# DLRM tower: embedding lookups, pairwise feature products and a three-layer MLP

A Trainium2 kernel in raw Bass, and a series of changes to it. Each change is traced through the code, then its result is given.

Eight small tables are looked up by one-hot matmuls on a high and a low part of each table, while two side tables and sixteen mixed tables are fetched by indirect gathers on Pool into `side_sb` and `mixed_sb`. The Tensor engine transposes the gathered rows group by group, and Vector or Scalar copies each group into `turned`, beside the dense features and the lookup results. For each quad of four samples `multiply` forms the feature products in PSUM, `keep` copies them into `products`, and the stores write each sample's own products to `products_dram`. `pairs` is loaded back from there in four parts, one per tile of 128 samples, and three matmul layers follow, with Vector and Scalar taking alternate outputs. Every hand-over between engines is ordered by an explicit semaphore count, and Tensor, Vector and Scalar follow the one step list `PLAN`.

## The inputs

The reference program's inputs, by name, type and shape:

~~~text
r_bottom_output: float32 [512, 128]
ids: int32 [512, 26]
tbl_0: float32 [1000, 128]
tbl_1: float32 [1250, 128]
tbl_2: float32 [125000, 128]
tbl_3: float32 [12500, 128]
tbl_4: float32 [12500, 128]
tbl_5: float32 [1000, 128]
tbl_6: float32 [1000, 128]
tbl_7: float32 [12500, 128]
tbl_8: float32 [12500, 128]
tbl_9: float32 [1250, 128]
tbl_10: float32 [12500, 128]
tbl_11: float32 [1250, 128]
tbl_12: float32 [12500, 128]
tbl_13: float32 [1250, 128]
tbl_14: float32 [1250, 128]
tbl_15: float32 [1250, 128]
tbl_16: float32 [1000, 128]
tbl_17: float32 [1000, 128]
tbl_18: float32 [1250, 128]
tbl_19: float32 [1250, 128]
tbl_20: float32 [12500, 128]
tbl_21: float32 [1000, 128]
tbl_22: float32 [1250, 128]
tbl_23: float32 [1250, 128]
tbl_24: float32 [12500, 128]
tbl_25: float32 [1250, 128]
W_top1: float32 [479, 512]
b_top1: float32 [512]
W_top2: float32 [512, 256]
b_top2: float32 [256]
W_top3: float32 [256, 1]
~~~

## The kernel

This version passes the check below.

~~~python
from contextlib import ExitStack
import numpy as np
import concourse.bass as bass
from concourse import mybir
F32 = mybir.dt.float32
F32R = mybir.dt.float32r
I32 = mybir.dt.int32
ALU = mybir.AluOpType
ACT = mybir.ActivationFunctionType
P = 128
BATCH = 512
TILES = BATCH // P
ROWS_OF = [1000, 1250, 125000, 12500, 12500, 1000, 1000, 12500, 12500, 1250, 12500, 1250, 12500,
           1250, 1250, 1250, 1000, 1000, 1250, 1250, 12500, 1000, 1250, 1250, 12500, 1250]
TABLES = len(ROWS_OF)
FEATURES = TABLES + 1
SLOTS = 28
QUAD = 4
QUADS = P // QUAD
MIXED_PER_SAMPLE = 16
SIDES = 2
BY_SIZE = sorted(range(TABLES), key=lambda f: ROWS_OF[f])
LOOKUP = BY_SIZE[:TABLES - MIXED_PER_SAMPLE - SIDES]
SIDE = BY_SIZE[len(LOOKUP):len(LOOKUP) + SIDES]
MIXED = BY_SIZE[len(LOOKUP) + SIDES:]
SLOT_TABLES = [None] + SIDE + LOOKUP + MIXED
FIRST_LOOKUP = 1 + SIDES
FIRST_MIXED = FIRST_LOOKUP + len(LOOKUP)
TABLE_PARTS, WIDE_PARTS = 125, 112
CHUNKS_OF = [ROWS_OF[f] // TABLE_PARTS for f in LOOKUP]
MOST_CHUNKS = max(CHUNKS_OF)
CHUNK_KINDS = sorted(set(CHUNKS_OF))
FIRST_CHUNK = [sum(CHUNKS_OF[:i]) for i in range(len(LOOKUP) + 1)]
RAW_RING = 3
SCALAR_CHUNKS_OF = [1] * len(LOOKUP)
SCALAR_CHUNKS = max(SCALAR_CHUNKS_OF)
VECTOR_CHUNKS_OF = [c - s for c, s in zip(CHUNKS_OF, SCALAR_CHUNKS_OF)]
FIRST_SCALAR = [sum(SCALAR_CHUNKS_OF[:i]) for i in range(len(LOOKUP) + 1)]
FIRST_VECTOR = [sum(VECTOR_CHUNKS_OF[:i]) for i in range(len(LOOKUP) + 1)]
FIRST_START = 1 + len(CHUNK_KINDS)
ONE_HOT_RING = 4
BANK = 512
GATHER_QUADS = P // MIXED_PER_SAMPLE // QUAD
GATHERS = BATCH // QUAD // GATHER_QUADS
TILE_GATHERS = GATHERS // TILES
FULL = 4
GATHERS_OF = [FULL] * (GATHERS // FULL - 1) + [3, 1]
BLOCKS = len(GATHERS_OF)
FIRST_GATHER = [sum(GATHERS_OF[:b]) for b in range(BLOCKS + 1)]
PAIR = 2
HALVES = QUAD // PAIR
HALF_START = 64
HALF_END = HALF_START + PAIR * SLOTS
QUAD_COLUMNS = 64
SPAN = 13
OTHERS = FEATURES - 1
ROWS = SLOTS * OTHERS
PARTS = [(0, 4), (4, 8), (8, 12), (12, 17)]
EARLY_PARTS = 2
LATE_BLOCK = 9
LATE_ORDER = "ot m ot m oo m to to m oo to m o to m t o t m m oo"
HIDDEN1, HIDDEN2 = 512, 256
OUTS1, OUTS2 = HIDDEN1 // P, HIDDEN2 // P
OUTS = OUTS1 + OUTS2 + 1
PER_CHUNK = 4
SPARE = P - PER_CHUNK * OTHERS
PAIR_LOADS = [(0, OTHERS * i, i, OTHERS, 3, PER_CHUNK, FEATURES) for i in range(PER_CHUNK)]
PAIR_LOADS += [(0, PER_CHUNK * OTHERS, SPAN - 1, SPARE, 1, 0, FEATURES),
               (1, PER_CHUNK * OTHERS, SPAN - 1 + SPARE * FEATURES, OTHERS - SPARE, 1, 0, FEATURES),
               (2, PER_CHUNK * OTHERS, SPAN, SPAN, 1, 0, 1)]
LAST_PART = len(PARTS) - 1
POOL_STORES, POOL_LOADS = [QUAD - 1], PAIR_LOADS[-2:]
CHUNK_ROWS = [P, PER_CHUNK * OTHERS + OTHERS - SPARE, PER_CHUNK * OTHERS + SPAN]
PAIR_CHUNKS = len(CHUNK_ROWS)
CHUNK_START = [sum(CHUNK_ROWS[:c]) for c in range(PAIR_CHUNKS + 1)]
PAIRS = CHUNK_START[-1]
TURN_BANKS, PRODUCT_BANKS, LAYER_BANKS = [0, 1], [2, 3, 4, 5], [6, 7]
def tile_of(b):
    return FIRST_GATHER[b] // TILE_GATHERS
def quads_of(b):
    first = FIRST_GATHER[b] - tile_of(b) * TILE_GATHERS
    return slice(first * GATHER_QUADS, (first + GATHERS_OF[b]) * GATHER_QUADS)
GROUPS = []
for tile in range(TILES):
    GROUPS.append(("side", tile))
    GROUPS += [("block", b) for b in range(BLOCKS) if tile_of(b) == tile]
def group_of(b):
    return GROUPS.index(("block", b))
def plan():
    steps, turned = [], 0
    def turn_up_to(n):
        nonlocal turned
        while turned <= min(n, len(GROUPS) - 1):
            steps.append(("turn", turned))
            turned += 1
    for i in range(len(LOOKUP)):
        steps.append(("lookup", i))
        if i >= 2:
            turn_up_to(i - 2)
    turn_up_to(len(LOOKUP) - 2)
    for b in range(LATE_BLOCK):
        turn_up_to(group_of(b + 1))
        steps.append(("multiply", b))
    late = {"t": ("turn", turned), "m": ("multiply", LATE_BLOCK), "o": ("output", 0)}
    for letter in LATE_ORDER.replace(" ", ""):
        steps.append(late[letter])
        late[letter] = (late[letter][0], late[letter][1] + 1)
    assert [n for _, n in late.values()] == [len(GROUPS), BLOCKS, EARLY_PARTS * OUTS]
    steps += [("layers", p) for p in range(EARLY_PARTS, len(PARTS))]
    return steps
PLAN = plan()
LAST_LOOKUP = PLAN.index(("lookup", len(LOOKUP) - 1))
COPIER = [1 if PLAN.index(("turn", n)) <= LAST_LOOKUP else n % 2 for n in range(len(GROUPS))]
def copies(n):
    return COPIER[:n + 1].count(COPIER[n])
def kept_by(which, blocks):
    return (blocks + 1 - which) // 2
def layer_turns(n):
    return n // 2 + 1
def bank_of(n):
    part, k = divmod(n, OUTS)
    if part < EARLY_PARTS:
        return LAYER_BANKS[n % 2]
    return (PRODUCT_BANKS + LAYER_BANKS + TURN_BANKS)[k]
def bank_user(n):
    return max((m for m in range(n) if bank_of(m) == bank_of(n)), default=None)
def columns_of(p):
    first, end = PARTS[p]
    return slice(*(FIRST_GATHER[b] * GATHER_QUADS * QUAD for b in (first, end)))
def width(p):
    return columns_of(p).stop - columns_of(p).start
def tile_and_quads(p):
    first, end = PARTS[p]
    return tile_of(first), slice(quads_of(first).start, quads_of(end - 1).stop)
def hardware_stores(p):
    return [j for j in range(QUAD) if p < LAST_PART or j not in POOL_STORES]
def sync_loads(p):
    return [load for load in PAIR_LOADS if p < LAST_PART or load not in POOL_LOADS]
def pair_order():
    number = {}
    for f in range(FEATURES):
        for g in range(f + 1, FEATURES):
            number[f, g] = len(number)
    feature = [0] + [f + 1 for f in SLOT_TABLES[1:]]
    order = np.zeros(PAIRS, np.int64)
    for chunk, part, row, rows, chunks, chunk_step, step in PAIR_LOADS:
        for c in range(chunks):
            for r in range(rows):
                f, g = divmod(row + c * chunk_step + r * step, OTHERS)
                f, g = feature[f], feature[g + 1]
                order[CHUNK_START[chunk + c] + part + r] = number[min(f, g), max(f, g)]
    assert sorted(order) == list(range(len(number)))
    return order
def dlrm_tower(nc, dense, side_ids, side_tables, lookup_ids, lookup_tables, mixed_ids, mixed_table, starts,
               w1, b1, w2, b2, w3, out):
    with ExitStack() as ctx:
        def sb(name, shape, dt=F32):
            return ctx.enter_context(nc.sbuf_tensor(name, shape, dt))
        def psum(name, shape):
            return ctx.enter_context(nc.psum_tensor(name, shape, F32))
        def sem(name):
            return ctx.enter_context(nc.semaphore(name))
        starts_sb = sb("starts_sb", [P, FIRST_START + FIRST_SCALAR[-1]])
        mixed_ids_sb = sb("mixed_ids_sb", [P, GATHERS], I32)
        mixed_rows_sb = sb("mixed_rows_sb", [P, GATHERS], I32)
        side_ids_sb = sb("side_ids_sb", [P, TILES, SIDES], I32)
        lookup_ids_sb = sb("lookup_ids_sb", [P, RAW_RING, BATCH], I32)
        identity = sb("identity", [P, P])
        side_sb = sb("side_sb", [P, TILES, SIDES, P])
        mixed_sb = sb("mixed_sb", [P, GATHERS, P])
        raw = sb("raw", [P, RAW_RING, MOST_CHUNKS, P])
        high = sb("high", [P, 2, MOST_CHUNKS, P], F32R)
        low = sb("low", [P, 2, MOST_CHUNKS, P], F32R)
        one_hot = sb("one_hot", [P, ONE_HOT_RING, BATCH], F32R)
        scalar_one_hot = sb("scalar_one_hot", [P, 2, SCALAR_CHUNKS, BATCH], F32R)
        distance = sb("distance", [P, BATCH])
        turned = sb("turned", [P, TILES, QUADS, QUAD, SLOTS])
        dense_turned = sb("dense_turned", [P, BATCH])
        products = sb("products", [HALF_END, 2, PAIR, OTHERS, QUADS])
        pairs = sb("pairs", [P, PAIR_CHUNKS, BATCH])
        w1_sb = sb("w1_sb", [P, PAIR_CHUNKS + 1, HIDDEN1])
        w2_sb = sb("w2_sb", [P, OUTS1, HIDDEN2])
        w3_sb = sb("w3_sb", [P, OUTS2])
        b1_sb = sb("b1_sb", [P, OUTS1])
        b2_sb = sb("b2_sb", [P, OUTS2])
        hidden1 = sb("hidden1", [P, OUTS1, P])
        hidden2 = sb("hidden2", [P, OUTS2, P])
        y_sb = sb("y_sb", [1, BATCH])
        products_dram = nc.dram_tensor("products_dram", (ROWS * BATCH,), F32, kind="Internal").ap()
        banks = psum("banks", [P, 8, BANK])
        turn_ps = banks[:, TURN_BANKS[0]:TURN_BANKS[-1] + 1, :].rearrange("p b (k d) -> p b k d", k=QUAD)
        product_ps = banks[:, PRODUCT_BANKS[0]:PRODUCT_BANKS[-1] + 1, :].rearrange(
            "p b (k d) -> p b k d", d=QUAD_COLUMNS)
        lookup_ps = banks[:, LAYER_BANKS[0]:LAYER_BANKS[-1] + 1, :]
        starts_in, mixed_ids_in, side_ids_in = sem("starts_in"), sem("mixed_ids_in"), sem("side_ids_in")
        lookup_ids_in = [sem(f"lookup_ids_in_{i}") for i in range(len(LOOKUP))]
        table_in = [sem(f"table_in_{i}") for i in range(len(LOOKUP))]
        dense_in, dense_spread, w1_in, w2_in, small_in = sem("dense_in"), sem("dense_spread"), sem("w1_in"), sem("w2_in"), sem("small_in")
        ones_set, identity_set, padding_set = sem("ones_set"), sem("identity_set"), sem("padding_set")
        mixed_rows_set = sem("mixed_rows_set")
        side_gathered = [sem(f"side_gathered_{t}") for t in range(TILES)]
        mixed_gathered = [sem(f"mixed_gathered_{b}") for b in range(BLOCKS)]
        high_set, low_set = sem("high_set"), sem("low_set")
        one_hot_set, scalar_one_hot_set, distance_set = sem("one_hot_set"), sem("scalar_one_hot_set"), sem("distance_set")
        chunk_used = sem("chunk_used")
        lookup_copied = sem("lookup_copied")
        group_turned = sem("group_turned")
        copied = [sem("copied_by_vector"), sem("copied_by_scalar")]
        block_multiplied = sem("block_multiplied")
        kept = [sem("kept_by_vector"), sem("kept_by_scalar")]
        stored = [sem(f"stored_{p}") for p in range(len(PARTS))]
        pairs_in = [sem(f"pairs_in_{p}") for p in range(len(PARTS))]
        stored_by_pool, pairs_in_by_pool = sem("stored_by_pool"), sem("pairs_in_by_pool")
        layer_done = sem("layer_done")
        layer_taken = [sem("layer_taken_by_vector"), sem("layer_taken_by_scalar")]
        y_stored = sem("y_stored")
        block = ctx.enter_context(nc.Block())
        def sample_rows(j):
            first = j // PAIR * HALF_START + j % PAIR * SLOTS
            return slice(first, first + SLOTS)
        def store_part(eng, p, samples, signal):
            for k, keeper in enumerate(kept):
                eng.wait_ge(keeper, kept_by(k, PARTS[p][1]))
            t, quads = tile_and_quads(p)
            n = quads.stop - quads.start
            start = ROWS * columns_of(p).start
            for j in samples:
                eng.dma_start(
                    bass.AP(products_dram.tensor, start + j * n,
                            [[OTHERS * width(p), SLOTS], [width(p), OTHERS], [1, n]]),
                    products[sample_rows(j), t % 2, j % PAIR, :, quads]).then_inc(signal, 16)
        def load_part(eng, p, loads, signal):
            eng.wait_ge(stored[p], 16 * len(hardware_stores(p)))
            if p == LAST_PART:
                eng.wait_ge(stored_by_pool, 16 * len(POOL_STORES))
            start = ROWS * columns_of(p).start
            for chunk, part, row, rows, chunks, chunk_step, step in loads:
                eng.dma_start(pairs[part:part + rows, chunk:chunk + chunks, columns_of(p)],
                              bass.AP(products_dram.tensor, start + row * width(p),
                                      [[step * width(p), rows], [chunk_step * width(p), chunks], [1, width(p)]])
                              ).then_inc(signal, 16)
        @block.gpsimd
        def _(pool):
            pool.memset(identity[:], 1.0).then_inc(ones_set, 1)
            pool.wait_ge(ones_set, 1)
            pool.affine_select(out=identity[:], in_=identity[:], compare_op=ALU.is_equal, fill=0.0, base=0,
                               pattern=[[-1, P]], channel_multiplier=1).then_inc(identity_set, 1)
            for t in range(TILES):
                if t == 0:
                    pool.wait_ge(side_ids_in, 16)
                for i in range(SIDES):
                    pool.indirect_dma_start(
                        side_sb[:, t, i, :], None, side_tables[i],
                        bass.IndirectOffsetOnAxis(ap=side_ids_sb[:, t, i:i + 1], axis=0),
                    ).then_inc(side_gathered[t], 16)
                if t == 0:
                    pool.wait_ge(mixed_rows_set, 1)
                for b in [b for b in range(BLOCKS) if tile_of(b) == t]:
                    for n in range(FIRST_GATHER[b], FIRST_GATHER[b + 1]):
                        pool.indirect_dma_start(
                            mixed_sb[:, n, :], None, mixed_table,
                            bass.IndirectOffsetOnAxis(ap=mixed_rows_sb[:, n:n + 1], axis=0),
                        ).then_inc(mixed_gathered[b], 16)
                        pool.engine_nop()
            store_part(pool, LAST_PART, POOL_STORES, stored_by_pool)
            load_part(pool, LAST_PART, POOL_LOADS, pairs_in_by_pool)
        @block.sync
        def _(sp):
            def load_table(i):
                for first, end in ((0, WIDE_PARTS), (WIDE_PARTS, TABLE_PARTS)):
                    sp.dma_start(raw[first:end, i % RAW_RING, 0:CHUNKS_OF[i], :].rearrange("p c d -> p (c d)"),
                                 lookup_tables[i].rearrange("(p c) d -> p (c d)", p=TABLE_PARTS)[first:end, :]
                                 ).then_inc(table_in[i], 16)
            def load_lookup_ids(i):
                sp.dma_start(lookup_ids_sb[:, i % RAW_RING, :], lookup_ids[i:i + 1, :].to_broadcast([P, BATCH])
                             ).then_inc(lookup_ids_in[i], 16)
            sp.dma_start(mixed_ids_sb[:], mixed_ids).then_inc(mixed_ids_in, 16)
            sp.dma_start(side_ids_sb[:].rearrange("p t i -> p (t i)"), side_ids).then_inc(side_ids_in, 16)
            load_table(0)
            load_lookup_ids(0)
            sp.dma_start(dense_turned[:], dense).then_inc(dense_in, 16)
            for i in range(1, RAW_RING):
                load_table(i)
                load_lookup_ids(i)
            for i in range(RAW_RING, len(LOOKUP)):
                sp.wait_ge(high_set, i - RAW_RING + 1)
                sp.wait_ge(low_set, i - RAW_RING + 1)
                load_table(i)
                sp.wait_ge(one_hot_set, FIRST_VECTOR[i - RAW_RING + 1])
                sp.wait_ge(distance_set, FIRST_SCALAR[i - RAW_RING + 1])
                load_lookup_ids(i)
            for c, rows in enumerate(CHUNK_ROWS + [P]):
                start = sum(CHUNK_ROWS[:c])
                sp.dma_start(w1_sb[0:rows, c, :], w1[start:start + rows, :]).then_inc(w1_in, 16)
            sp.dma_start(w2_sb[:], w2.rearrange("(c p) n -> p c n", p=P)).then_inc(w2_in, 16)
            sp.dma_start(w3_sb[:], w3).then_inc(small_in, 16)
            sp.dma_start(b1_sb[:], b1).then_inc(small_in, 16)
            sp.dma_start(b2_sb[:], b2).then_inc(small_in, 16)
            for p in range(len(PARTS)):
                if p < LAST_PART:
                    store_part(sp, p, hardware_stores(p), stored[p])
                load_part(sp, p, sync_loads(p), pairs_in[p])
            for which in range(2):
                n = len(PARTS) * OUTS - 1 - which
                sp.wait_ge(layer_taken[n % 2], layer_turns(n))
            sp.dma_start(out, y_sb[:]).then_inc(y_stored, 16)
            sp.wait_ge(y_stored, 16)
        @block.tensor
        def _(pe):
            def lookup(i):
                pe.wait_ge(high_set, i + 1)
                pe.wait_ge(low_set, i + 1)
                if i >= 2:
                    pe.wait_ge(lookup_copied, i - 1)
                for c in range(CHUNKS_OF[i]):
                    if c < VECTOR_CHUNKS_OF[i]:
                        n = FIRST_VECTOR[i] + c
                        pe.wait_ge(one_hot_set, n + 1)
                        columns = one_hot[0:TABLE_PARTS, n % ONE_HOT_RING, :]
                    else:
                        k = c - VECTOR_CHUNKS_OF[i]
                        pe.wait_ge(scalar_one_hot_set, FIRST_SCALAR[i] + k + 1)
                        columns = scalar_one_hot[0:TABLE_PARTS, i % 2, k, :]
                    pe.matmul(lookup_ps[:, i % 2, :], high[0:TABLE_PARTS, i % 2, c, :], columns,
                              start=(c == 0), stop=False)
                    last = pe.matmul(lookup_ps[:, i % 2, :], low[0:TABLE_PARTS, i % 2, c, :], columns,
                                     start=False, stop=(c == CHUNKS_OF[i] - 1))
                    last.then_inc(chunk_used, 1)
            def turn(n):
                kind, m = GROUPS[n]
                if kind == "side":
                    pe.wait_ge(side_gathered[m], 16 * SIDES)
                    sources = [side_sb[:, m, i, :] for i in range(SIDES)]
                else:
                    pe.wait_ge(mixed_gathered[m], 16 * GATHERS_OF[m])
                    sources = [mixed_sb[:, i, :] for i in range(FIRST_GATHER[m], FIRST_GATHER[m + 1])]
                if n >= 2:
                    pe.wait_ge(copied[COPIER[n - 2]], copies(n - 2))
                for k, source in enumerate(sources):
                    last = pe.transpose(turn_ps[:, n % 2, k, :], source, identity[:])
                last.then_inc(group_turned, 1)
            def multiply(b):
                t, quads = tile_of(b), quads_of(b)
                if b == 0:
                    pe.wait_ge(padding_set, 1)
                    pe.wait_ge(dense_spread, 1)
                    pe.wait_ge(lookup_copied, len(LOOKUP))
                if b == 0 or tile_of(b - 1) < t:
                    side = GROUPS.index(("side", t))
                    pe.wait_ge(copied[COPIER[side]], copies(side))
                pe.wait_ge(copied[COPIER[group_of(b)]], copies(group_of(b)))
                user = b - len(PRODUCT_BANKS)
                if user >= 0:
                    pe.wait_ge(kept[user % 2], kept_by(user % 2, user + 1))
                for k in range(quads.stop - quads.start):
                    q = quads.start + k
                    for h in range(HALVES):
                        samples = slice(h * PAIR, (h + 1) * PAIR)
                        rows = slice(h * HALF_START, h * HALF_START + PAIR * SLOTS)
                        last = pe.matmul(product_ps[rows, b % len(PRODUCT_BANKS), k, 0:PAIR * OTHERS],
                                         turned[:, t, q, samples, :].rearrange("p j f -> p (j f)"),
                                         turned[:, t, q, samples, 1:FEATURES], start=True, stop=True)
                last.then_inc(block_multiplied, 1)
            def out(n, rows=P):
                return banks[0:rows, bank_of(n), 0:width(n // OUTS)]
            def open_bank(n):
                if bank_user(n) is not None:
                    pe.wait_ge(layer_taken[bank_user(n) % 2], layer_turns(bank_user(n)))
                elif bank_of(n) in TURN_BANKS:
                    group = len(GROUPS) - 2 + (len(GROUPS) + bank_of(n)) % 2
                    pe.wait_ge(copied[COPIER[group]], copies(group))
                elif bank_of(n) in PRODUCT_BANKS:
                    for k, keeper in enumerate(kept):
                        pe.wait_ge(keeper, kept_by(k, BLOCKS))
            def await_taken(n):
                pe.wait_ge(layer_taken[n % 2], layer_turns(n))
            def await_pairs(p):
                pe.wait_ge(pairs_in[p], 16 * len(sync_loads(p)))
                if p == LAST_PART:
                    pe.wait_ge(pairs_in_by_pool, 16 * len(POOL_LOADS))
            def add_dense(n):
                p, h = divmod(n, OUTS)
                t, quads = tile_and_quads(p)
                samples = dense_turned[:, t * P:(t + 1) * P].rearrange("d (j q) -> d j q", j=QUAD)[:, :, quads]
                pe.matmul(out(n).rearrange("h (j q) -> h j q", j=QUAD), w1_sb[:, PAIR_CHUNKS, h * P:(h + 1) * P],
                          samples, start=True, stop=False)
            def add_pairs(n):
                p, h = divmod(n, OUTS)
                for c, rows in enumerate(CHUNK_ROWS):
                    last = pe.matmul(out(n), w1_sb[0:rows, c, h * P:(h + 1) * P], pairs[0:rows, c, columns_of(p)],
                                     start=False, stop=(c == PAIR_CHUNKS - 1))
                return last
            def add_hidden1(n, c):
                p, k = divmod(n, OUTS)
                h = k - OUTS1
                return pe.matmul(out(n), w2_sb[:, c, h * P:(h + 1) * P], hidden1[:, c, 0:width(p)],
                                 start=(c == 0), stop=(c == OUTS1 - 1))
            def y(n):
                p = n // OUTS
                for c in range(OUTS2):
                    await_taken(p * OUTS + OUTS1 + c)
                    last = pe.matmul(out(n, 1), w3_sb[:, c:c + 1], hidden2[:, c, 0:width(p)],
                                     start=(c == 0), stop=(c == OUTS2 - 1))
                return last
            def output(n):
                p, k = divmod(n, OUTS)
                open_bank(n)
                if k < OUTS1:
                    add_dense(n)
                    await_pairs(p)
                    last = add_pairs(n)
                elif k < OUTS1 + OUTS2:
                    for c in range(OUTS1):
                        await_taken(p * OUTS + c)
                        last = add_hidden1(n, c)
                else:
                    last = y(n)
                last.then_inc(layer_done, 1)
            def layers(p):
                first = p * OUTS
                for n in range(first, first + OUTS1):
                    open_bank(n)
                    add_dense(n)
                await_pairs(p)
                for n in range(first, first + OUTS1):
                    add_pairs(n).then_inc(layer_done, 1)
                for n in range(first + OUTS1, first + OUTS1 + OUTS2):
                    open_bank(n)
                    for c in range(OUTS1 - 1):
                        await_taken(first + c)
                        add_hidden1(n, c)
                await_taken(first + OUTS1 - 1)
                for n in range(first + OUTS1, first + OUTS1 + OUTS2):
                    add_hidden1(n, OUTS1 - 1).then_inc(layer_done, 1)
                open_bank(first + OUTS - 1)
                y(first + OUTS - 1).then_inc(layer_done, 1)
            pe.wait_ge(identity_set, 1)
            for bank in PRODUCT_BANKS:
                for k in range(BANK // P):
                    pe.matmul(banks[:, bank, k * P:(k + 1) * P], identity[:], identity[:], start=True, stop=True)
            for step, n in PLAN:
                if step == "lookup":
                    lookup(n)
                elif step == "turn":
                    turn(n)
                elif step == "multiply":
                    multiply(n)
                elif step == "output":
                    if n == 0:
                        pe.wait_ge(dense_in, 16)
                        pe.wait_ge(w1_in, 16 * (PAIR_CHUNKS + 1))
                        pe.wait_ge(w2_in, 16)
                        pe.wait_ge(small_in, 16 * 3)
                    output(n)
                else:
                    layers(n)
        def copy_group(copy, eng, which, n):
            if COPIER[n] != which:
                return
            kind, m = GROUPS[n]
            eng.wait_ge(group_turned, n + 1)
            if kind == "side":
                copy(turned[:, m, :, :, 1:FIRST_LOOKUP].rearrange("p q j f -> p f j q"),
                     turn_ps[:, n % 2, 0:SIDES, :].rearrange("p f (j q) -> p f j q", j=QUAD)
                     ).then_inc(copied[which], 1)
            else:
                copy(turned[:, tile_of(m), quads_of(m), :, FIRST_MIXED:FEATURES],
                     turn_ps[:, n % 2, 0:GATHERS_OF[m], :].rearrange("p i (q j f) -> p (i q) j f", q=GATHER_QUADS,
                                                                     j=QUAD)
                     ).then_inc(copied[which], 1)
        def keep(copy, eng, which, b):
            if b % 2 != which:
                return
            t = tile_of(b)
            eng.wait_ge(block_multiplied, b + 1)
            if t >= 2 and tile_of(b - 1) < t:
                eng.wait_ge(stored[t - 2], 16 * len(hardware_stores(t - 2)))
            quads = quads_of(b)
            copy(products[:, t % 2, :, :, quads].rearrange("p j g q -> p q (j g)"),
                 product_ps[0:HALF_END, b % len(PRODUCT_BANKS), 0:quads.stop - quads.start, 0:PAIR * OTHERS]
                 ).then_inc(kept[which], 1)
        def take_output(copy, relu, eng, which, n):
            if n % 2 != which:
                return
            p, k = divmod(n, OUTS)
            eng.wait_ge(layer_done, n + 1)
            source = banks[:, bank_of(n), 0:width(p)]
            if k < OUTS1:
                done = relu(hidden1[:, k, 0:width(p)], source, b1_sb[:, k:k + 1])
            elif k < OUTS1 + OUTS2:
                done = relu(hidden2[:, k - OUTS1, 0:width(p)], source, b2_sb[:, k - OUTS1:k - OUTS1 + 1])
            else:
                t, quads = tile_and_quads(p)
                done = copy(y_sb[:, t * P:(t + 1) * P].rearrange("o (j q) -> o j q", j=QUAD)[:, :, quads],
                            source[0:1, :].rearrange("o (j q) -> o j q", j=QUAD))
            done.then_inc(layer_taken[which], 1)
        @block.vector
        def _(dve):
            def relu(dst, src, bias):
                return dve.tensor_scalar(dst, src, bias, 0.0, ALU.add, ALU.max)
            def make_one_hot(i, c):
                n = FIRST_VECTOR[i] + c
                if n >= ONE_HOT_RING:
                    table = max(m for m in range(i + 1) if FIRST_VECTOR[m] <= n - ONE_HOT_RING)
                    dve.wait_ge(chunk_used, FIRST_CHUNK[table] + n - ONE_HOT_RING - FIRST_VECTOR[table] + 1)
                kind = 1 + CHUNK_KINDS.index(CHUNKS_OF[i])
                dve.tensor_scalar(one_hot[0:TABLE_PARTS, n % ONE_HOT_RING, :],
                                  lookup_ids_sb[0:TABLE_PARTS, i % RAW_RING, :],
                                  float(-c), starts_sb[0:TABLE_PARTS, kind:kind + 1],
                                  ALU.add, ALU.is_equal).then_inc(one_hot_set, 1)
            def make_one_hots(i):
                dve.wait_ge(lookup_ids_in[i], 16)
                make_one_hot(i, 0)
                dve.wait_ge(table_in[i], 16 * 2)
                dve.wait_ge(high_set, i + 1)
                if i >= 2:
                    dve.wait_ge(chunk_used, FIRST_CHUNK[i - 1])
                size = (slice(0, TABLE_PARTS), slice(0, CHUNKS_OF[i]))
                dve.tensor_tensor(low[size[0], i % 2, size[1], :], raw[size[0], i % RAW_RING, size[1], :],
                                  high[size[0], i % 2, size[1], :].bitcast(F32), ALU.subtract
                                  ).then_inc(low_set, 1)
                for c in range(1, VECTOR_CHUNKS_OF[i]):
                    make_one_hot(i, c)
            dve.memset(turned[:, :, :, :, FEATURES:SLOTS].rearrange("p t q j f -> p (t q j) f"), 0.0
                       ).then_inc(padding_set, 1)
            dve.wait_ge(mixed_ids_in, 16)
            dve.wait_ge(starts_in, 16)
            dve.tensor_scalar(mixed_rows_sb[:], mixed_ids_sb[:], starts_sb[:, 0:1], None, ALU.add
                              ).then_inc(mixed_rows_set, 1)
            for step, n in PLAN:
                if step == "lookup":
                    make_one_hots(n)
                elif step == "turn":
                    copy_group(dve.tensor_copy, dve, 0, n)
                elif step == "multiply":
                    keep(dve.tensor_copy, dve, 0, n)
                elif step == "output":
                    if n == 0:
                        dve.wait_ge(small_in, 16 * 3)
                    take_output(dve.tensor_copy, relu, dve, 0, n)
                else:
                    for k in range(OUTS):
                        take_output(dve.tensor_copy, relu, dve, 0, n * OUTS + k)
        @block.scalar
        def _(act):
            def relu(dst, src, bias):
                return act.activation(dst, src, ACT.Relu, bias=bias)
            def round_table(i):
                act.wait_ge(table_in[i], 16 * 2)
                if i >= 2:
                    act.wait_ge(chunk_used, FIRST_CHUNK[i - 1])
                act.copy(high[0:TABLE_PARTS, i % 2, 0:CHUNKS_OF[i], :],
                         raw[0:TABLE_PARTS, i % RAW_RING, 0:CHUNKS_OF[i], :]).then_inc(high_set, 1)
            def make_one_hots(i):
                act.wait_ge(lookup_ids_in[i], 16)
                if i >= 2:
                    act.wait_ge(chunk_used, FIRST_CHUNK[i - 1])
                for k in range(SCALAR_CHUNKS_OF[i]):
                    n = FIRST_SCALAR[i] + k
                    if n >= 1:
                        act.wait_ge(scalar_one_hot_set, n)
                    act.activation(distance[0:TABLE_PARTS, :], lookup_ids_sb[0:TABLE_PARTS, i % RAW_RING, :],
                                   ACT.Square, bias=starts_sb[0:TABLE_PARTS, FIRST_START + n:FIRST_START + n + 1]
                                   ).then_inc(distance_set, 1)
                    act.wait_ge(distance_set, n + 1)
                    act.activation(scalar_one_hot[0:TABLE_PARTS, i % 2, k, :], distance[0:TABLE_PARTS, :],
                                   ACT.Relu, bias=1.0, scale=-1.0).then_inc(scalar_one_hot_set, 1)
            def copy_lookup(i):
                act.wait_ge(chunk_used, FIRST_CHUNK[i + 1])
                act.copy(turned[:, :, :, :, FIRST_LOOKUP + i].rearrange("p t q j -> p t j q"),
                         lookup_ps[:, i % 2, :].rearrange("p (t j q) -> p t j q", t=TILES, j=QUAD)
                         ).then_inc(lookup_copied, 1)
            act.dma_start(starts_sb[:], starts).then_inc(starts_in, 16)
            round_table(0)
            act.wait_ge(starts_in, 16)
            make_one_hots(0)
            round_table(1)
            make_one_hots(1)
            act.wait_ge(dense_in, 16)
            act.copy(turned[:, :, :, :, 0].rearrange("p t q j -> p t j q"),
                     dense_turned[:].rearrange("p (t j q) -> p t j q", t=TILES, j=QUAD)).then_inc(dense_spread, 1)
            for step, n in PLAN:
                if step == "lookup":
                    copy_lookup(n)
                    if n + 2 < len(LOOKUP):
                        round_table(n + 2)
                        make_one_hots(n + 2)
                elif step == "turn":
                    copy_group(act.copy, act, 1, n)
                elif step == "multiply":
                    keep(act.copy, act, 1, n)
                    if n == BLOCKS - 1:
                        store_part(act, LAST_PART, hardware_stores(LAST_PART), stored[LAST_PART])
                elif step == "output":
                    if n == 0:
                        act.wait_ge(small_in, 16 * 3)
                    take_output(act.copy, relu, act, 1, n)
                else:
                    for k in range(OUTS):
                        take_output(act.copy, relu, act, 1, n * OUTS + k)
def kernel(**inputs):
    import numpy as np
    import concourse.bacc as bacc
    from concourse import mybir
    from concourse.bass_utils import run_bass_kernel_spmd
    nc = bacc.Bacc("TRN2", target_bir_lowering=False, num_devices=1)
    arrays = {}
    def arg(name, array):
        arrays["in_" + name] = a = np.ascontiguousarray(array)
        return nc.dram_tensor("in_" + name, a.shape, mybir.dt.from_np(a.dtype), kind="ExternalInput").ap()
    def columns(v):
        return np.asarray(v).reshape(-1, P).T
    ids = np.asarray(inputs["ids"])
    tables = [np.asarray(inputs[f"tbl_{f}"]) for f in range(TABLES)]
    mixed_ids = ids[:, MIXED].reshape(TILES, QUAD, TILE_GATHERS, GATHER_QUADS, MIXED_PER_SAMPLE)
    mixed_ids = mixed_ids.transpose(3, 1, 4, 0, 2).reshape(P, GATHERS)
    side_ids = ids[:, SIDE].reshape(TILES, P, SIDES).transpose(1, 0, 2).reshape(P, TILES * SIDES)
    starts = np.zeros((P, FIRST_START + FIRST_SCALAR[-1]), np.float32)
    table_start = [sum(ROWS_OF[f] for f in MIXED[:i]) for i in range(MIXED_PER_SAMPLE)]
    starts[:, 0] = np.tile(np.array(table_start), GATHER_QUADS * QUAD)
    for k, chunks in enumerate(CHUNK_KINDS):
        starts[:, 1 + k] = np.arange(P) * chunks
    for i, chunks in enumerate(CHUNKS_OF):
        for k in range(SCALAR_CHUNKS_OF[i]):
            starts[:, FIRST_START + FIRST_SCALAR[i] + k] = -(np.arange(P) * chunks + VECTOR_CHUNKS_OF[i] + k)
    w1 = np.asarray(inputs["W_top1"])
    w1 = np.concatenate([w1[:PAIRS][pair_order()], w1[PAIRS:]])
    out = nc.dram_tensor("out_y", (1, BATCH), F32, kind="ExternalOutput").ap()
    dlrm_tower(
        nc, arg("dense", np.asarray(inputs["r_bottom_output"]).T),
        arg("side_ids", side_ids), [arg(f"tbl_{f}", tables[f]) for f in SIDE],
        arg("lookup_ids", ids[:, LOOKUP].T), [arg(f"tbl_{f}", tables[f]) for f in LOOKUP],
        arg("mixed_ids", mixed_ids), arg("mixed_table", np.concatenate([tables[f] for f in MIXED])),
        arg("starts", starts), arg("w1", w1), arg("b1", columns(inputs["b_top1"])),
        arg("w2", inputs["W_top2"]), arg("b2", columns(inputs["b_top2"])),
        arg("w3", columns(inputs["W_top3"])), out)
    result = run_bass_kernel_spmd(nc, [arrays], core_ids=[0])
    return np.asarray(result.results[0]["out_y"]).reshape(BATCH, 1)
~~~

## The check

Each version is built for the chip and then run in the instruction-level simulator with its race detector on. The run must end, and the outputs must be finite and agree with the reference within bounds. A version can fail by a data race (a PSUM bank conflict among them), a semaphore race, a deadlock, NaN or inf, wrong values, a read of memory that it has not written, or a refusal by the build. The simulator fills memory that was never written with NaN and refuses most reads of bytes that still belong to an earlier tile.

## Change 1, to the kernel above

~~~diff
--- before.py
+++ after.py
@@ -39,6 +39,7 @@
 FIRST_VECTOR = [sum(VECTOR_CHUNKS_OF[:i]) for i in range(len(LOOKUP) + 1)]
 FIRST_START = 1 + len(CHUNK_KINDS)
 ONE_HOT_RING = 4
+WARM_UPS = 14
 BANK = 512
 GATHER_QUADS = P // MIXED_PER_SAMPLE // QUAD
 GATHERS = BATCH // QUAD // GATHER_QUADS
@@ -47,11 +48,6 @@
 GATHERS_OF = [FULL] * (GATHERS // FULL - 1) + [3, 1]
 BLOCKS = len(GATHERS_OF)
 FIRST_GATHER = [sum(GATHERS_OF[:b]) for b in range(BLOCKS + 1)]
-PAIR = 2
-HALVES = QUAD // PAIR
-HALF_START = 64
-HALF_END = HALF_START + PAIR * SLOTS
-QUAD_COLUMNS = 64
 SPAN = 13
 OTHERS = FEATURES - 1
 ROWS = SLOTS * OTHERS
@@ -113,8 +109,6 @@
 COPIER = [1 if PLAN.index(("turn", n)) <= LAST_LOOKUP else n % 2 for n in range(len(GROUPS))]
 def copies(n):
     return COPIER[:n + 1].count(COPIER[n])
-def kept_by(which, blocks):
-    return (blocks + 1 - which) // 2
 def layer_turns(n):
     return n // 2 + 1
 def bank_of(n):
@@ -176,7 +170,7 @@
         distance = sb("distance", [P, BATCH])
         turned = sb("turned", [P, TILES, QUADS, QUAD, SLOTS])
         dense_turned = sb("dense_turned", [P, BATCH])
-        products = sb("products", [HALF_END, 2, PAIR, OTHERS, QUADS])
+        products = sb("products", [QUAD * SLOTS, 2, QUAD, OTHERS, QUADS])
         pairs = sb("pairs", [P, PAIR_CHUNKS, BATCH])
         w1_sb = sb("w1_sb", [P, PAIR_CHUNKS + 1, HIDDEN1])
         w2_sb = sb("w2_sb", [P, OUTS1, HIDDEN2])
@@ -190,7 +184,7 @@
         banks = psum("banks", [P, 8, BANK])
         turn_ps = banks[:, TURN_BANKS[0]:TURN_BANKS[-1] + 1, :].rearrange("p b (k d) -> p b k d", k=QUAD)
         product_ps = banks[:, PRODUCT_BANKS[0]:PRODUCT_BANKS[-1] + 1, :].rearrange(
-            "p b (k d) -> p b k d", d=QUAD_COLUMNS)
+            "p (two b) (k d) -> p two b k d", two=2, d=P)
         lookup_ps = banks[:, LAYER_BANKS[0]:LAYER_BANKS[-1] + 1, :]
         starts_in, mixed_ids_in, side_ids_in = sem("starts_in"), sem("mixed_ids_in"), sem("side_ids_in")
         lookup_ids_in = [sem(f"lookup_ids_in_{i}") for i in range(len(LOOKUP))]
@@ -215,12 +209,9 @@
         layer_taken = [sem("layer_taken_by_vector"), sem("layer_taken_by_scalar")]
         y_stored = sem("y_stored")
         block = ctx.enter_context(nc.Block())
-        def sample_rows(j):
-            first = j // PAIR * HALF_START + j % PAIR * SLOTS
-            return slice(first, first + SLOTS)
         def store_part(eng, p, samples, signal):
-            for k, keeper in enumerate(kept):
-                eng.wait_ge(keeper, kept_by(k, PARTS[p][1]))
+            for keeper in kept:
+                eng.wait_ge(keeper, PARTS[p][1])
             t, quads = tile_and_quads(p)
             n = quads.stop - quads.start
             start = ROWS * columns_of(p).start
@@ -228,7 +219,7 @@
                 eng.dma_start(
                     bass.AP(products_dram.tensor, start + j * n,
                             [[OTHERS * width(p), SLOTS], [width(p), OTHERS], [1, n]]),
-                    products[sample_rows(j), t % 2, j % PAIR, :, quads]).then_inc(signal, 16)
+                    products[j * SLOTS:(j + 1) * SLOTS, t % 2, j, :, quads]).then_inc(signal, 16)
         def load_part(eng, p, loads, signal):
             eng.wait_ge(stored[p], 16 * len(hardware_stores(p)))
             if p == LAST_PART:
@@ -340,7 +331,7 @@
                     last = pe.transpose(turn_ps[:, n % 2, k, :], source, identity[:])
                 last.then_inc(group_turned, 1)
             def multiply(b):
-                t, quads = tile_of(b), quads_of(b)
+                t, quads, half = tile_of(b), quads_of(b), GATHERS_OF[b] * GATHER_QUADS // 2
                 if b == 0:
                     pe.wait_ge(padding_set, 1)
                     pe.wait_ge(dense_spread, 1)
@@ -349,17 +340,14 @@
                     side = GROUPS.index(("side", t))
                     pe.wait_ge(copied[COPIER[side]], copies(side))
                 pe.wait_ge(copied[COPIER[group_of(b)]], copies(group_of(b)))
-                user = b - len(PRODUCT_BANKS)
-                if user >= 0:
-                    pe.wait_ge(kept[user % 2], kept_by(user % 2, user + 1))
-                for k in range(quads.stop - quads.start):
+                if b >= 2:
+                    for keeper in kept:
+                        pe.wait_ge(keeper, b - 1)
+                for k in range(2 * half):
                     q = quads.start + k
-                    for h in range(HALVES):
-                        samples = slice(h * PAIR, (h + 1) * PAIR)
-                        rows = slice(h * HALF_START, h * HALF_START + PAIR * SLOTS)
-                        last = pe.matmul(product_ps[rows, b % len(PRODUCT_BANKS), k, 0:PAIR * OTHERS],
-                                         turned[:, t, q, samples, :].rearrange("p j f -> p (j f)"),
-                                         turned[:, t, q, samples, 1:FEATURES], start=True, stop=True)
+                    last = pe.matmul(product_ps[0:QUAD * SLOTS, b % 2, k // half, k % half, 0:QUAD * OTHERS],
+                                     turned[:, t, q, :, :].rearrange("p j f -> p (j f)"),
+                                     turned[:, t, q, :, 1:FEATURES], start=True, stop=True)
                 last.then_inc(block_multiplied, 1)
             def out(n, rows=P):
                 return banks[0:rows, bank_of(n), 0:width(n // OUTS)]
@@ -370,8 +358,8 @@
                     group = len(GROUPS) - 2 + (len(GROUPS) + bank_of(n)) % 2
                     pe.wait_ge(copied[COPIER[group]], copies(group))
                 elif bank_of(n) in PRODUCT_BANKS:
-                    for k, keeper in enumerate(kept):
-                        pe.wait_ge(keeper, kept_by(k, BLOCKS))
+                    for keeper in kept:
+                        pe.wait_ge(keeper, BLOCKS)
             def await_taken(n):
                 pe.wait_ge(layer_taken[n % 2], layer_turns(n))
             def await_pairs(p):
@@ -469,15 +457,13 @@
                                                                      j=QUAD)
                      ).then_inc(copied[which], 1)
         def keep(copy, eng, which, b):
-            if b % 2 != which:
-                return
-            t = tile_of(b)
+            t, half = tile_of(b), GATHERS_OF[b] * GATHER_QUADS // 2
             eng.wait_ge(block_multiplied, b + 1)
             if t >= 2 and tile_of(b - 1) < t:
                 eng.wait_ge(stored[t - 2], 16 * len(hardware_stores(t - 2)))
-            quads = quads_of(b)
-            copy(products[:, t % 2, :, :, quads].rearrange("p j g q -> p q (j g)"),
-                 product_ps[0:HALF_END, b % len(PRODUCT_BANKS), 0:quads.stop - quads.start, 0:PAIR * OTHERS]
+            q = quads_of(b).start + which * half
+            copy(products[:, t % 2, :, :, q:q + half].rearrange("p j g q -> p q (j g)"),
+                 product_ps[0:QUAD * SLOTS, b % 2, which, 0:half, 0:QUAD * OTHERS]
                  ).then_inc(kept[which], 1)
         def take_output(copy, relu, eng, which, n):
             if n % 2 != which:
~~~

The change makes `multiply` compute each quad in one matmul on 112 rows, gives each block two product banks, and has both engines keep every block, one bank each, into a wider `products`. Two things are to be checked: whether both `kept` counts cover every read of a `product_ps` bank before `multiply` rewrites it, and whether `store_part` reads from `products` exactly each sample's own block.

`half` is 4 for blocks 0 to 14, 3 for block 15 and 1 for block 16. Block b writes pair `b % 2`, bank `k // half`, group `k % half`, so the first `half` quads fill one bank of the pair and the rest the other. `keep` runs for every block on both engines: Vector reads bank 0 of the pair, Scalar bank 1, and each adds one to its own `kept`. The pair's previous user is block b - 2, and `pe.wait_ge(keeper, b - 1)` on both keepers means blocks 0 to b - 2 are kept. Before the layers take these banks, `open_bank` asks both for 17. Every read is covered.

A matmul puts sample j's 28 slots on rows from 28j and its 26 features in columns from 26j. `(j g)` carries that order into `products`, so `products[j * SLOTS:(j + 1) * SLOTS, t % 2, j, :, quads]` is the diagonal block. The store waits for both keepers at 4, 8, 12 or 17, so both halves are present, and reuse of `t % 2` waits for `stored[t - 2]`. The stores read the right products.

Verdict: it passes the check.

Result: the version passed the check.

## Change 2, on top of change 1

~~~diff
--- before.py
+++ after.py
@@ -71,6 +71,9 @@
 CHUNK_START = [sum(CHUNK_ROWS[:c]) for c in range(PAIR_CHUNKS + 1)]
 PAIRS = CHUNK_START[-1]
 TURN_BANKS, PRODUCT_BANKS, LAYER_BANKS = [0, 1], [2, 3, 4, 5], [6, 7]
+FLIGHT = 2
+def block_of_gather(n):
+    return max(b for b in range(BLOCKS) if FIRST_GATHER[b] <= n)
 def tile_of(b):
     return FIRST_GATHER[b] // TILE_GATHERS
 def quads_of(b):
@@ -248,11 +251,13 @@
                     pool.wait_ge(mixed_rows_set, 1)
                 for b in [b for b in range(BLOCKS) if tile_of(b) == t]:
                     for n in range(FIRST_GATHER[b], FIRST_GATHER[b + 1]):
+                        if n >= FLIGHT:
+                            earlier = block_of_gather(n - FLIGHT)
+                            pool.wait_ge(mixed_gathered[earlier], 16 * (n - FLIGHT - FIRST_GATHER[earlier] + 1))
                         pool.indirect_dma_start(
                             mixed_sb[:, n, :], None, mixed_table,
                             bass.IndirectOffsetOnAxis(ap=mixed_rows_sb[:, n:n + 1], axis=0),
                         ).then_inc(mixed_gathered[b], 16)
-                        pool.engine_nop()
             store_part(pool, LAST_PART, POOL_STORES, stored_by_pool)
             load_part(pool, LAST_PART, POOL_LOADS, pairs_in_by_pool)
         @block.sync
@@ -423,9 +428,8 @@
                 open_bank(first + OUTS - 1)
                 y(first + OUTS - 1).then_inc(layer_done, 1)
             pe.wait_ge(identity_set, 1)
-            for bank in PRODUCT_BANKS:
-                for k in range(BANK // P):
-                    pe.matmul(banks[:, bank, k * P:(k + 1) * P], identity[:], identity[:], start=True, stop=True)
+            for _ in range(WARM_UPS):
+                pe.matmul(turn_ps[:, 0, 0, :], identity[:], identity[:], start=True, stop=True)
             for step, n in PLAN:
                 if step == "lookup":
                     lookup(n)
~~~

The change replaces `engine_nop` after each mixed gather with a wait, before each gather from the third on, on the gather `FLIGHT` places earlier, and points the warm-up matmuls at `turn_ps`. Two things are to be checked: whether each new wait on `mixed_gathered` is sound while a later gather may increment the same semaphore, and whether `multiply` alone writes every `product_ps` element that `keep` reads.

All four gathers of block 0 signal one semaphore through `.then_inc(mixed_gathered[b], 16)`. Gathers 0 and 1 are issued without the new wait, since `n >= FLIGHT` is false. Before gather 2, `earlier` is 0 and the threshold is 16 * (2 - 2 - 0 + 1) = 16, while the two gathers already issued add 32 together.

The wait is meant for gather 0. The Trainium skill, "DMA: Bandwidth & Descriptors", states that with two DMAs in flight on one semaphore the later one's completions can fill the earlier one's count. So 16 may be met by gather 1, and the value does not say which gather landed: a semaphore race. A chip's data would not suffer, because gather 2 writes its own `mixed_sb[:, 2, :]` and `turn` waits for all 64; the check's rule is what breaks.

`multiply` covers `k` from 0 to `2 * half - 1`, with 112 rows and 104 columns in groups 0 to `half - 1` of both banks. `keep` reads exactly `0:QUAD * SLOTS`, `0:half`, `0:QUAD * OTHERS`. That place holds without the old warm-ups, but the wait already fails.

Verdict: it fails with a semaphore race.

Result: the version failed with a semaphore race.

~~~text
SemaphoreRace: Pool (I-71) waits for semaphore $132 mixed_gathered_0 >= 16, which can be met by Pool (I-65) (incremented it to 16) and also by Pool (I-68) (incremented it to 32): on hardware the wait may pass after either.
~~~

## Change 3, on top of change 1

~~~diff
--- before.py
+++ after.py
@@ -71,6 +71,9 @@
 CHUNK_START = [sum(CHUNK_ROWS[:c]) for c in range(PAIR_CHUNKS + 1)]
 PAIRS = CHUNK_START[-1]
 TURN_BANKS, PRODUCT_BANKS, LAYER_BANKS = [0, 1], [2, 3, 4, 5], [6, 7]
+FLIGHT = 2
+def block_of_gather(n):
+    return max(b for b in range(BLOCKS) if FIRST_GATHER[b] <= n)
 def tile_of(b):
     return FIRST_GATHER[b] // TILE_GATHERS
 def quads_of(b):
@@ -248,6 +251,9 @@
                     pool.wait_ge(mixed_rows_set, 1)
                 for b in [b for b in range(BLOCKS) if tile_of(b) == t]:
                     for n in range(FIRST_GATHER[b], FIRST_GATHER[b + 1]):
+                        if n >= FLIGHT:
+                            earlier = block_of_gather(n - FLIGHT)
+                            pool.wait_ge(mixed_gathered[earlier], 16 * (n - FLIGHT - FIRST_GATHER[earlier] + 1))
                         pool.indirect_dma_start(
                             mixed_sb[:, n, :], None, mixed_table,
                             bass.IndirectOffsetOnAxis(ap=mixed_rows_sb[:, n:n + 1], axis=0),
@@ -423,9 +429,8 @@
                 open_bank(first + OUTS - 1)
                 y(first + OUTS - 1).then_inc(layer_done, 1)
             pe.wait_ge(identity_set, 1)
-            for bank in PRODUCT_BANKS:
-                for k in range(BANK // P):
-                    pe.matmul(banks[:, bank, k * P:(k + 1) * P], identity[:], identity[:], start=True, stop=True)
+            for _ in range(WARM_UPS):
+                pe.matmul(turn_ps[:, 0, 0, :], identity[:], identity[:], start=True, stop=True)
             for step, n in PLAN:
                 if step == "lookup":
                     lookup(n)
~~~

The change adds, before each mixed gather from the third on, a wait on the gather `FLIGHT` places earlier, keeps `engine_nop`, and points the warm-up matmuls at `turn_ps` instead of the product banks. Two things are to be checked: whether every element that `keep` reads from `product_ps` is written by `multiply`, and whether each `mixed_gathered` threshold is sound with two gathers in flight on one semaphore.

For block b, `multiply` issues `2 * half` matmuls, each on rows 0:112 and columns 0:104 of group `k % half` in bank `k // half`. `keep` on Vector and on Scalar reads rows `0:QUAD * SLOTS`, groups `0:half` and columns `0:QUAD * OTHERS` of bank `which`. With `half` equal to 4, 3 or 1, both sides name the same elements, so the first place holds although the warm-ups no longer touch the product banks.

Gathers 0 and 1 both signal `mixed_gathered[0]`, 16 each, and go out without the new wait. The `pool.engine_nop()` behind each names no semaphore, so it does not wait for the gather to land. Before gather 2 the threshold is 16 * (2 - 2 - 0 + 1) = 16, while 32 are on their way. By the Trainium skill, "DMA: Bandwidth & Descriptors", a second DMA in flight on one semaphore can fill the first one's count, so either gather may satisfy the wait.

That is a semaphore race at the first new wait. On a chip no bytes hang on it: each gather has its own `mixed_sb` slot, and `turn` waits for the full 64.

Verdict: it fails with a semaphore race.

Result: the version failed with a semaphore race.

~~~text
SemaphoreRace: Pool (I-73) waits for semaphore $132 mixed_gathered_0 >= 16, which can be met by Pool (I-65) (incremented it to 16) and also by Pool (I-69) (incremented it to 32): on hardware the wait may pass after either.
~~~
